# A change to a kernel

A Trainium2 kernel in Tile for eight cores. Each change is traced through the code before it is run; then its result is given, and at the end why.

## The inputs

From the reference program:

~~~python
kernel_name = 'mk_seq_postln_d1_jaxref_r8_caba97'
~~~

The reference program's inputs, by name, type and shape, before any split over the cores:

~~~text
L0_attn_x: bfloat16 [8, 256, 128]
L0_attn_gamma: bfloat16 [128]
L0_attn_beta: bfloat16 [128]
L0_attn_w_qkv: bfloat16 [384, 128]
L0_ffn_wq: bfloat16 [128, 128]
L0_ffn_wk: bfloat16 [32, 128]
L0_ffn_wv: bfloat16 [32, 128]
L0_ffn_wo: bfloat16 [128, 128]
L0_ffn_q_gain: bfloat16 [16]
L0_ffn_k_gain: bfloat16 [4]
L0_ffn_fc_s1: bfloat16 [8, 128, 64]
L0_ffn_fc_s2: bfloat16 [8, 512, 64]
L0_ffn_fc_mix: bfloat16 [8, 512, 128]
L0_ffn_fc_logits: bfloat16 [8]
L0_ffn_pj_s1: bfloat16 [8, 512, 64]
L0_ffn_pj_s2: bfloat16 [8, 128, 64]
L0_ffn_pj_mix: bfloat16 [8, 128, 512]
L0_ffn_pj_logits: bfloat16 [8]
~~~

## The kernel

This version passes the check below.

~~~python
import math
import ml_dtypes
import numpy as np
import concourse.bass as bass
from concourse import mybir
from concourse.libnrt import PhysicalAddress, get_dma_mask_from_physical
BF = mybir.dt.bfloat16
F32 = mybir.dt.float32
U32 = mybir.dt.uint32
ALU = mybir.AluOpType
ACT = mybir.ActivationFunctionType
AX = mybir.AxisListType
ET = mybir.EngineType
LN_EPS = 1e-5
EPS = 1e-6
ISQ8 = 8.0 ** -0.5
def input_shard_spec():
    return {"L0_attn_x": (("core_a", "core_b", "hbm"), None, None)}
def _consts():
    p = np.arange(128)
    maskj = (((p[:, None] // 8) % 4) == np.arange(4)[None, :]).astype(np.float64)
    t = np.arange(256, dtype=np.float32)
    inv = 1.0 / 10000.0 ** (np.arange(0, 8, 2, dtype=np.float32) / 8)
    fr = np.outer(t, inv).astype(np.float32)
    cos, sin = np.cos(fr), np.sin(fr)
    cs = np.concatenate([cos, cos, sin, sin], axis=1)
    cs = cs.reshape(2, 128, 16).transpose(1, 0, 2).reshape(128, 32)
    cf = np.concatenate([cs, maskj], axis=1).astype(np.float32)
    return np.ascontiguousarray(cf)
def _bc(ap, pos, n):
    u = ap.unsqueeze(pos)
    shape = list(u.shape)
    shape[pos] = n
    return u.broadcast_to(shape)
def kernel(tc, ins, outs):
    nc = tc.nc
    out = outs[0]
    x = ins["L0_attn_x"]
    V, S, G, T, SP = nc.vector, nc.scalar, nc.gpsimd, nc.tensor, nc.sync
    cf_d = nc.inline_tensor(_consts(), name="cf_const")
    with (
        tc.sbuf_pool(name="sb", bufs=1) as sb,
        tc.psum_pool(name="pm", bufs=1) as pm,
    ):
        uid = [0]
        def st(shape, dt=BF, name=None):
            uid[0] += 1
            return sb.tile(shape, dt, name=f"{name or 't'}_{uid[0]}")
        BUFS = {"sc": 4, "mid": 2, "w": 1, "po": 1}
        def pt_(tag, shape, dt=F32):
            uid[0] += 1
            return pm.tile(shape, dt, name=f"{tag}_{uid[0]}", tag=tag, bufs=BUFS[tag])
        cf = st([128, 36], F32, "cf")
        xall = st([128, 2, 128], BF, "x")
        xt = [xall[:, t] for t in range(2)]
        wqkv = st([128, 3, 128], BF, "wqkv")
        w2n = st([128, 128], BF, "w2n")
        w2kv = st([64, 128], BF, "w2kv")
        won = st([128, 128], BF, "won")
        gb = st([128, 2], BF, "gb")
        gains = st([128, 20], BF, "gains")
        lg = st([128, 2, 8], BF, "lg")
        ident = st([128, 128], BF, "ident")[:]
        causal = st([128, 128], BF, "causal")[:]
        maskf = cf[:, 32:36]
        ln_eps = st([128, 1], F32, "eps")
        vaug = [st([128, 16, 9], BF, f"va{t}") for t in range(2)]
        vaug2 = [st([128, 4, 9], BF, f"vb{t}") for t in range(2)]
        qp = [st([128, 20, 32], BF, f"qp{t}") for t in range(2)]
        names = ("fc", "pj")
        nin = {"fc": 2, "pj": 8}
        nt_in = {"fc": 1, "pj": 4}
        nt_out = {"fc": 4, "pj": 1}
        S1 = {n: st([128, nt_in[n], 128], BF, f"s1{n}") for n in names}
        S2 = {n: [st([128, nt_out[n], 128], BF, f"s2{n}") for _ in range(2)] for n in names}
        WM = {n: [st([128, nt_out[n], nin[n] * 64], BF, f"wm{n}") for _ in range(2)] for n in names}
        D = [st([128, 24, 64], BF, f"D{k}") for k in range(2)]
        mine = st([128, 2, 128], BF, "mine")
        every = st([128, 8, 2, 128], BF, "every")
        with tc.manual_schedule(engines={ET.PE, ET.Activation, ET.DVE, ET.Pool, ET.SP}):
            SP.dma_start(xall[:], x[0].rearrange("(t p) e -> p t e", p=128))
            SP.dma_start(wqkv[:], ins["L0_attn_w_qkv"].rearrange("(c p) e -> p c e", p=128))
            for i, n in enumerate(("L0_ffn_fc_logits", "L0_ffn_pj_logits")):
                SP.dma_start(lg[:, i, :], _bc(ins[n][:], 0, 128))
            SP.dma_start(cf[:], cf_d[:, :])
            S.dma_start(gb[:, 0:1], ins["L0_attn_gamma"][:].unsqueeze(1))
            S.dma_start(gb[:, 1:2], ins["L0_attn_beta"][:].unsqueeze(1))
            S.preload_act_table_set("natural_log_exp_and_others")
            G.memset(ident, 0.0)
            G.affine_select(out=ident, in_=ident, pattern=[[-1, 128]], compare_op=ALU.not_equal,
                            fill=1.0, base=0, channel_multiplier=1)
            G.dma_start(w2n[:], ins["L0_ffn_wq"][:, :])
            G.dma_start(w2kv[0:32, :], ins["L0_ffn_wk"][:, :])
            G.dma_start(w2kv[32:64, :], ins["L0_ffn_wv"][:, :])
            G.memset(causal, 1.0)
            G.affine_select(out=causal, in_=causal, pattern=[[1, 128]], compare_op=ALU.is_ge,
                            fill=0.0, base=0, channel_multiplier=-1)
            G.dma_start(gains[:, 0:16], _bc(ins["L0_ffn_q_gain"][:], 0, 128))
            G.dma_start(gains[:, 16:20], _bc(ins["L0_ffn_k_gain"][:], 0, 128))
            G.dma_start(won[:], ins["L0_ffn_wo"][:, :])
            V.memset(ln_eps[:], LN_EPS)
            for v in vaug + vaug2:
                V.memset(v[:], 1.0)
            for v in qp:
                V.memset(v[:], 0.0)
            for n in names:
                for k in range(2):
                    V.memset(S2[n][k][:], 0.0)
            mv1 = st([128, 2, 2], F32, "mv")
            bs1 = [st([128, 6], F32, "bs") for _ in range(2)]
            for t in range(2):
                V.bn_stats(bs1[t][:], xt[t])
            for t in range(2):
                V.bn_aggr(mv1[:, t], bs1[t][:])
            ln1 = st([128, 2], F32, "ln1")
            rs1 = st([128, 2], F32, "rs1")
            S.activation(ln1[:], mv1[:, :, 1], ACT.Ln, bias=ln_eps[:])
            S.activation(rs1[:], ln1[:], ACT.Exp, scale=-0.5)
            wT = st([128, 3, 128], BF, "wT")
            pw3 = pt_("w", [128, 3, 128], BF)
            for c in range(3):
                T.transpose(pw3[:, c, :], wqkv[:, c, :], ident)
            S.copy(wT[:], pw3[:])
            xn = [st([128, 128], BF, f"xn{t}") for t in range(2)]
            xnT = [st([128, 128], BF, f"xnT{t}") for t in range(2)]
            psx = [pt_("sc", [128, 128], BF) for _ in range(2)]
            for t in range(2):
                V.tensor_scalar(xn[t][:], xt[t], mv1[:, t, 0:1], rs1[:, t : t + 1], ALU.subtract, ALU.mult)
                T.transpose(psx[t][:], xn[t][:], ident)
            top = st([128, 2, 8], F32, "top")
            idx = st([128, 2, 8], U32, "idx")
            lgf = st([128, 2, 8], F32, "lgf")
            V.tensor_copy(lgf[:], lg[:])
            for t in range(2):
                V.tensor_scalar(xnT[t][:], psx[t][:], gb[:, 0:1], gb[:, 1:2], ALU.mult, ALU.add)
            for i in (1, 0):
                V.max(top[:, i, :], lgf[:, i, :])
            for i in (1, 0):
                V.max_index(idx[:, i, :], top[:, i, :], lgf[:, i, :])
            e2 = st([128, 2, 2], F32, "e2")
            V.tensor_tensor(e2[:], top[:, :, 0:2], _bc(top[:, :, 0], 2, 2), ALU.subtract)
            def vload(E, i, k):
                return E.value_load(idx[0:1, i, k : k + 1], min_val=0, max_val=7)
            def load_bank(i, k, r, parts):
                n = names[i]
                if "w" in parts:
                    SP.dma_start(
                        WM[n][k][:],
                        ins[f"L0_ffn_{n}_mix"][bass.ds(r, 1)].rearrange("b (t p) e -> p (b t) e", p=128),
                    )
                if "1" in parts:
                    SP.dma_start(
                        S1[n][:, :, bass.ts(k, 64)],
                        ins[f"L0_ffn_{n}_s1"][bass.ds(r, 1)].rearrange("b (t p) e -> p (b t) e", p=128),
                    )
                if "2" in parts:
                    s2v = ins[f"L0_ffn_{n}_s2"][bass.ds(r, 1)].rearrange("b (t a p) e -> a p (b t) e", a=2, p=64)
                    for a in range(2):
                        SP.dma_start(S2[n][k][64 * a : 64 * a + 64, :, bass.ts(a, 64)], s2v[a])
            rp = [vload(SP, 1, k) for k in range(2)]
            for k in range(2):
                load_bank(1, k, rp[k], "w")
            rf = [vload(SP, 0, k) for k in range(2)]
            for k in range(2):
                load_bank(0, k, rf[k], "w2")
            for k in range(2):
                load_bank(0, k, rf[k], "1")
            for k in range(2):
                load_bank(1, k, rp[k], "12")
            qbd = [st([128, 4, 128], BF, f"qbd{t}") for t in range(2)]
            kT = [st([128, 128], BF, f"kT{t}") for t in range(2)]
            pqa = [pt_("mid", [128, 2, 128]) for _ in range(2)]
            pqb = [pt_(("w", "po")[t], [128, 128]) for t in range(2)]
            pv_ = pt_("sc", [128, 2, 128])
            for t in range(2):
                T.matmul(pqa[t][:, 0, :], lhsT=wT[:, 0, :], rhs=xnT[t][:], start=True, stop=True)
                T.matmul(pqa[t][:, 1, :], lhsT=wT[:, 1, :], rhs=xnT[t][:], start=True, stop=True)
                T.matmul(pqb[t][:], lhsT=wT[:, 0, :], rhs=xnT[t][:], start=True, stop=True)
            for t in range(2):
                T.matmul(pv_[:, t, :], lhsT=xnT[t][:], rhs=wT[:, 2, :], start=True, stop=True)
            def qk_evac(t):
                V.tensor_tensor(qbd[t][:, 0:2], _bc(pqa[t][:, 0, :], 1, 2), _bc(maskf[:, 0:2], 2, 128), ALU.mult)
                for j in (2, 3):
                    S.activation(qbd[t][:, j, :], pqb[t][:], ACT.Copy, scale=maskf[:, j : j + 1])
                V.tensor_copy(kT[t][:], pqa[t][:, 1, :])
            def v_evac():
                for t in range(2):
                    V.tensor_copy(vaug[t][:, :, 0:8], pv_[:, t, :].rearrange("p (h d) -> p h d", d=8))
            qk2 = [st([128, 5, 128], BF, f"qk2{t}") for t in range(2)]
            q2 = [v[:, 0:4] for v in qk2]
            k2 = [v[:, 4] for v in qk2]
            x2T = [st([128, 128], BF, f"x2T{t}") for t in range(2)]
            po_all = pt_("po", [128, 2, 16, 9])
            half = [(0, 0, g) for g in range(4)] + [(1, 1, g) for g in range(4)] + [(1, 0, g) for g in range(4)]
            UN = [(a, t, kt, g) for a in range(2) for (t, kt, g) in half]
            sct, pt = {}, {}
            def score(n):
                a, t, kt, g = UN[n]
                K, q, k = ((32, qbd, kT), (8, q2, k2))[a]
                sct[n] = pt_("sc", [128, 4, 128])
                T.matmul(
                    sct[n][:], lhsT=k[kt][32 * g : 32 * g + K, :], rhs=q[t][32 * g : 32 * g + K, :, :],
                    start=True, stop=True, tile_position=(32 * g, 0),
                )
            def ex(n):
                pt[n] = st([128, 4, 128], BF, "p")
                S.activation(pt[n][:], sct[n][:], ACT.Exp, scale=ISQ8)
            def mask(n, E=V):
                if E is V:
                    V.tensor_tensor(pt[n][:], pt[n][:], _bc(causal, 1, 4), ALU.mult)
                else:
                    G.affine_select(
                        out=pt[n][:], in_=pt[n][:], pattern=[[0, 4], [1, 128]],
                        compare_op=ALU.is_ge, fill=0.0, base=0, channel_multiplier=-1,
                    )
            def pv(n):
                a, t, kt, g = UN[n]
                for j in range(4):
                    h = 4 * g + j
                    v = vaug2[kt][:, g, :] if a else vaug[kt][:, h, :]
                    ns = [n] if t == 0 else [n - 4, n]
                    for i, m in enumerate(ns):
                        mk = UN[m][2]
                        v = vaug2[mk][:, g, :] if a else vaug[mk][:, h, :]
                        T.matmul(
                            po_all[:, t, h, :], lhsT=pt[m][:, j, :], rhs=v,
                            start=(i == 0), stop=(i == len(ns) - 1),
                        )
            def norm(t):
                rc = st([128, 16], F32, "rc")
                V.reciprocal(rc[:], po_all[:, t, :, 8])
                o = st([128, 16, 8], BF, "o")
                V.tensor_tensor(o[:], po_all[:, t, :, 0:8], _bc(rc[:], 2, 8), ALU.mult)
                return o[:].rearrange("p h d -> p (h d)")
            wc = st([128, 352], BF, "wc")
            cx = {}
            cmean = st([128, 2], F32, "cm")
            def prep_wc_s():
                junk = st([128, 128], BF, "junk")
                for i, (w, n) in enumerate(((w2n, 128), (w2kv, 64))):
                    S.activation(junk[:n], w[:], ACT.Copy, scale=1.0 / 128, accum_out=cmean[:n, i : i + 1])
            def prep_wc_a():
                for i, (k, w, n) in enumerate((("q", w2n, 128), ("kv", w2kv, 64))):
                    cx[k] = st([128, 128], BF, "cw")
                    V.tensor_scalar(cx[k][:n], w[:], cmean[:n, i : i + 1], None, ALU.subtract)
            def prep_wc_b():
                pq = pt_("w", [128, 192], BF)
                T.transpose(pq[:, 0:128], cx["q"][:], ident)
                T.transpose(pq[:, 128:192], cx["kv"][:64], ident[:64, :64])
                cx["p"] = pq
            def prep_wc_c():
                pq = cx["p"]
                V.tensor_copy(
                    wc[:, 0:128].rearrange("p (j g d) -> p j g d", j=4, g=4),
                    pq[:, 0:128].rearrange("p (g j d) -> p j g d", j=4, g=4),
                )
                V.tensor_copy(wc[:, 128:160], pq[:, 128:160])
                V.tensor_copy(wc[:, 320:352], pq[:, 160:192])
            def prep_wc_r():
                wv_ = wc[:, 0:160].rearrange("p (s h d) -> p s h d", h=2, d=4)
                wr_ = wc[:, 160:320].rearrange("p (s h d) -> p s h d", h=2, d=4)
                G.tensor_copy(wr_[:, :, 0, :], wv_[:, :, 1, :])
                G.tensor_scalar(wr_[:, :, 1, :], wv_[:, :, 0, :], -1.0, None, ALU.mult)
            tab = [st([128, 2, 20, 8], F32, "tab") for _ in range(2)]
            gsg = st([128, 20], F32, "gsg")
            def prep_tab(t):
                if t == 0:
                    G.tensor_copy(
                        gsg[:, 0:16].rearrange("p (j g) -> p j g", j=4),
                        gains[:, 0:16].rearrange("p (g j) -> p j g", j=4),
                    )
                    G.tensor_copy(gsg[:, 16:20], gains[:, 16:20])
                for i in range(2):
                    G.tensor_tensor(
                        tab[t][:, i], _bc(gsg[:], 2, 8),
                        _bc(cf[:, t * 16 + i * 8 : t * 16 + i * 8 + 8], 1, 20), ALU.mult,
                    )
            cc_ = st([128, 3], F32, "cc")
            def coef_b():
                sm = st([128, 2], F32, "sm")
                ii = st([128, 2], U32, "ii")
                V.tensor_reduce(sm[:], e2[:], AX.X, ALU.add)
                V.tensor_scalar(ii[:], idx[:, 0, 0:2], 1, None, ALU.bitwise_and)
                V.reciprocal(sm[:], sm[:])
                odd = st([128, 2], F32, "odd")
                ccol = st([128, 2], F32, "ccol")
                for k in range(2):
                    pk = slice(64 * k, 64 * k + 64)
                    V.tensor_tensor(ccol[pk, :], e2[pk, :, k], sm[pk, :], ALU.mult)
                    V.tensor_copy(odd[pk, 1:2], ii[pk, k : k + 1])
                V.tensor_tensor(cc_[:, 1:2], odd[:, 1:2], ccol[:, 0:1], ALU.mult)
                V.tensor_tensor(cc_[:, 0:1], ccol[:, 0:1], cc_[:, 1:2], ALU.subtract)
                V.tensor_copy(cc_[:, 2:3], ccol[:, 1:2])
            def evac(E, dst, src):
                (V.tensor_copy if E is V else S.copy)(dst, src)
            woT = st([128, 128], BF, "woT")
            A = [st([128, 128], BF, f"A{d}") for d in range(2)]
            T2f = st([128, 2, 512], BF, "T2f")
            Wfc = st([128, 512], BF, "Wfc")
            WoFc = st([128, 512], BF, "WoFc")
            s1T = st([128, 512], BF, "s1T")
            T2p = st([128, 8, 128], BF, "T2p")
            Wpj = st([128, 4, 128], BF, "Wpj")
            wp = {}
            def roll(k, h):
                if h == 0:
                    wp["r", k] = vload(G, 1, k)
                src = WM["pj"][k][:, 0].rearrange("p (d g) -> p g d", g=8)
                G.tensor_copy(D[k][:, bass.ds((16, 8)[h] - wp["r", k], 8), :], src)
            def wo_pe():
                wp["wo"] = pt_("w", [128, 128], BF)
                T.transpose(wp["wo"][:], won[:], ident)
            def a_pe():
                wp["a"] = pt_("w", [128, 128], BF)
                T.transpose(wp["a"][:], S1["fc"][:, 0, :], ident)
            def a_ev(E):
                for d in range(2):
                    V.tensor_scalar(A[d][:], wp["a"][:], cc_[:, d : d + 1], None, ALU.mult)
            def t2f_pe(g, ts=range(4)):
                if ts[0] == 0:
                    wp["t", g] = pt_("w", [128, 512])
                p2 = wp["t", g]
                for t in ts:
                    for k in range(2):
                        T.matmul(
                            p2[64 * k : 64 * k + 64, bass.ts(t, 128)],
                            lhsT=WM["fc"][k][:, t, :].rearrange("p (d g) -> p g d", g=2)[:, g, :],
                            rhs=S2["fc"][k][:, t, :], start=True, stop=True, tile_position=(0, 64 * k),
                        )
            def wfc_pe():
                wp["f"] = pt_("w", [128, 512])
                for d in range(2):
                    for g in range(2):
                        T.matmul(
                            wp["f"][64 * g : 64 * g + 64, :], lhsT=A[d][:, bass.ts(g, 64)],
                            rhs=T2f[:, (g + d) % 2, :], start=(d == 0), stop=(d == 1), tile_position=(0, 64 * g),
                        )
            def wofc_pe():
                wp["of"] = pt_("w", [128, 512])
                T.matmul(wp["of"][:], lhsT=won[:], rhs=Wfc[:], start=True, stop=True)
            def s1p_pe():
                wp["s1"] = pt_("w", [128, 512], BF)
                for t in range(4):
                    T.transpose(wp["s1"][:, bass.ts(t, 128)], S1["pj"][:, t, :], ident)
            def s1p_ev():
                V.tensor_scalar(s1T[:], wp["s1"][:], cc_[:, 2:3], None, ALU.mult)
            def t2p_pe(h):
                p2 = wp["p", h] = pt_("w", [128, 4, 128])
                for g in range(4):
                    for k in range(2):
                        T.matmul(
                            p2[64 * k : 64 * k + 64, g, :], lhsT=D[k][:, 8 + 4 * h + g, :],
                            rhs=S2["pj"][k][:, 0, :], start=True, stop=True, tile_position=(0, 64 * k),
                        )
            def wpj_pe():
                pw = wp["pj"] = pt_("w", [128, 4, 128])
                for g in range(8):
                    T.matmul(
                        pw[64 * (g % 2) : 64 * (g % 2) + 64, g // 2, :],
                        lhsT=s1T[:, bass.ts(g, 64)], rhs=T2p[:, g, :], start=True, stop=True,
                        tile_position=(0, 64 * (g % 2)),
                    )
            c = [dict(), dict()]
            def ch_T0(t):
                c[t]["ps"] = pt_("mid", [128, 128])
                T.matmul(c[t]["ps"][:], lhsT=xt[t], rhs=ident, start=True, stop=False)
            def ch_T1(t):
                T.matmul(c[t]["ps"][:], lhsT=c[t]["o"], rhs=ident, start=False, stop=True)
            def ch_y(t, E):
                yT = c[t]["yT"] = st([128, 128], BF, "yT")
                y = c[t]["y"] = st([128, 128], BF, "y")
                if E is V:
                    evac(V, yT[:], c[t]["ps"][:])
                V.tensor_tensor(y[:], c[t]["o"], xt[t], ALU.add)
                if E is not V:
                    evac(E, yT[:], c[t]["ps"][:])
                bs = st([128, 6], F32, "bs")
                mv = c[t]["mv"] = st([128, 2], F32, "mv")
                V.bn_stats(bs[:], y[:])
                V.bn_aggr(mv[:], bs[:])
            def ch_pp(t):
                c[t]["pa"] = pt_("mid", [128, 160])
                T.matmul(c[t]["pa"][:], lhsT=c[t]["yT"][:], rhs=wc[:, 0:160], start=True, stop=True)
                c[t]["pp"] = pt_("mid", [128, 352])
                T.matmul(c[t]["pp"][:], lhsT=c[t]["yT"][:], rhs=wc[:], start=True, stop=True)
            def ch_u(t):
                ms = c[t]["ms"] = st([128, 22], F32, "ms")
                u1 = c[t]["u1"] = st([128, 1], F32, "u1")
                v = c[t]["mv"][:, 1:2]
                V.tensor_scalar(u1[:], v, EPS * (1 + EPS), EPS * EPS * LN_EPS, ALU.mult, ALU.add)
                V.tensor_scalar(ms[:, 20:21], v, 1 - EPS * EPS, EPS * LN_EPS * (1 - EPS), ALU.mult, ALU.add)
                V.tensor_scalar(ms[:, 21:22], v, 1 - EPS * (1 + EPS), LN_EPS * (1 - EPS * EPS), ALU.mult, ALU.add)
            def p3(ap):
                return ap.rearrange("p (s d) -> p s d", d=8)
            def ch_sq(t):
                c[t]["sq"] = st([128, 20, 8], F32, "sq")
                S.activation(c[t]["sq"][:], p3(c[t]["pa"][:]), ACT.Square, scale=ISQ8)
            def ch_t1(t):
                c[t]["t1"] = st([128, 20, 8], F32, "t1")
                V.tensor_tensor(c[t]["t1"][:], p3(c[t]["pp"][:, 0:160]), tab[t][:, 0], ALU.mult)
            def ch_red(t):
                V.tensor_reduce(c[t]["ms"][:, 0:20], c[t]["sq"][:], AX.X, ALU.add)
            def ch_ln(t):
                rr = c[t]["rr"] = st([128, 22], F32, "rr")
                S.activation(rr[:], c[t]["ms"][:], ACT.Ln, bias=c[t]["u1"][:])
            def ch_exp(t):
                rr = c[t]["rr"]
                S.activation(rr[:], rr[:], ACT.Exp, scale=-0.5)
            def ch_t2(t):
                t2 = st([128, 20, 8], F32, "t2")
                V.tensor_tensor(t2[:], p3(c[t]["pp"][:, 160:320]), tab[t][:, 1], ALU.mult)
                V.tensor_tensor(c[t]["t1"][:], c[t]["t1"][:], t2[:], ALU.add)
            def ch_qp(t):
                V.tensor_tensor(qp[t][:, :, 0:8], c[t]["t1"][:], _bc(c[t]["rr"][:, 0:20], 2, 8), ALU.mult)
            def ch_vb(t):
                V.tensor_scalar(vaug2[t][:, :, 0:8], p3(c[t]["pp"][:, 320:352]),
                                c[t]["rr"][:, 20:21], None, ALU.mult)
            def ch_tr(t):
                p = c[t]["pt"] = pt_("mid", [128, 5, 128], BF)
                for s in (4, 0, 1, 2, 3):
                    T.transpose(p[:, s, :], qp[t][:, 4 * s : 4 * s + 4, :].rearrange("p a b -> p (a b)"), ident)
            def ch_ev(t):
                p = c[t]["pt"]
                V.tensor_copy(qk2[t][:], p[:])
            def x2_a(t):
                xx = c[t]["xx"] = st([128, 128], BF, "x2")
                V.tensor_scalar(xx[:], c[t]["y"][:], c[t]["mv"][:, 0:1], c[t]["rr"][:, 21:22],
                                ALU.subtract, ALU.mult)
            def x2_b(t):
                c[t]["px"] = pt_("w", [128, 128], BF)
                T.transpose(c[t]["px"][:], c[t]["xx"][:], ident)
            def x2_c(t):
                V.tensor_copy(x2T[t][:], c[t]["px"][:])
            f = [dict(), dict()]
            def f_T(t):
                f[t]["ps"] = pt_("w", [128, 128], BF)
                T.transpose(f[t]["ps"][:], f[t]["o"], ident)
                f[t]["yT"] = st([128, 128], BF, "y2T")
                V.tensor_copy(f[t]["yT"][:], f[t]["ps"][:])
            def f_h(t):
                yT = f[t]["yT"]
                if t:
                    pa, pb = pt_("sc", [128, 2, 128]), pt_("sc", [128, 2, 128])
                    f[t]["ph"] = (pa[:], pb[:])
                    dst = [pa[:, 0], pa[:, 1], pb[:, 0], pb[:, 1]]
                    f[t]["px"] = pt_("sc", [128, 128])
                    f[t]["pj"] = pt_("mid", [128, 128])
                else:
                    pa = pt_("mid", [128, 4, 128])
                    f[t]["ph"] = (pa[:],)
                    dst = [pa[:, i] for i in range(4)]
                    f[t]["px"] = pt_("mid", [128, 128])
                px = f[t]["px"]
                for i in range(4):
                    cs = bass.ts(i, 128)
                    T.matmul(dst[i], lhsT=Wfc[:, cs], rhs=x2T[t][:], start=True, stop=False)
                    T.matmul(dst[i], lhsT=WoFc[:, cs], rhs=yT[:], start=False, stop=True)
                T.matmul(px[:], lhsT=x2T[t][:], rhs=ident, start=True, stop=False)
                T.matmul(px[:], lhsT=yT[:], rhs=woT[:], start=False, stop=True)
            def f_r(t):
                ph, px = f[t]["ph"], f[t]["px"]
                hs = f[t]["hs"] = st([128, 4, 128], BF, "hs")
                hr = st([128, 4, 128], BF, "hr")
                n = 2 if t else 4
                V.tensor_scalar(hr[:, 0:n], ph[0], 0.0, None, ALU.max)
                V.tensor_tensor(hs[:, 0:n], hr[:, 0:n], hr[:, 0:n], ALU.mult)
                if t:
                    S.activation(hr[:, 2:4], ph[1], ACT.Relu)
                    S.activation(hs[:, 2:4], hr[:, 2:4], ACT.Square)
                ss = f[t]["ss"] = st([128, 1], F32, "ss")
                sqj = st([128, 128], F32, "sqj")
                x3 = f[t]["x3"] = st([128, 128], F32, "x3")
                S.activation(sqj[:], px[:], ACT.Square, accum_out=ss[:])
                S.copy(x3[:], px[:])
                V.tensor_scalar(ss[:], ss[:], 1.0 / 128, EPS, ALU.mult, ALU.add)
                V.reciprocal(ss[:], ss[:])
            def f_p(t):
                if t == 0:
                    f[t]["pj"] = pt_("mid", [128, 128])
                pj, hs = f[t]["pj"], f[t]["hs"]
                for i in range(4):
                    T.matmul(pj[:], lhsT=hs[:, i, :], rhs=Wpj[:, i, :], start=(i == 0), stop=(i == 3))
                x4 = f[t]["x4"] = st([128, 128], F32, "x4")
                V.scalar_tensor_tensor(x4[:], pj[:], f[t]["ss"][:], f[t]["x3"][:], ALU.mult, ALU.add)
                bs = st([128, 6], F32, "bs")
                mv = f[t]["mv"] = st([128, 2], F32, "mv")
                V.bn_stats(bs[:], x4[:])
                V.bn_aggr(mv[:], bs[:])
            def f_n(t):
                rs = st([128, 2], F32, "rs")
                mv = f[t]["mv"]
                S.activation(rs[:, 0:1], mv[:, 1:2], ACT.Ln, bias=ln_eps[:])
                S.activation(rs[:, 1:2], rs[:, 0:1], ACT.Exp, scale=-0.5)
                V.tensor_scalar(mine[:, t, :], f[t]["x4"][:], mv[:, 0:1], rs[:, 1:2], ALU.subtract, ALU.mult)
            prep_wc_s()
            S.activation(e2[:], e2[:], ACT.Exp)
            prep_wc_a()
            qk_evac(0)
            qk_evac(1)
            v_evac()
            prep_wc_b()
            prep_wc_c()
            for n in range(4):
                score(n)
            prep_tab(0)
            prep_wc_r()
            ch_T0(0)
            wo_pe()
            coef_b()
            ex(0); ex(1)
            mask(0); mask(1)
            score(4); score(5); pv(0); pv(1)
            ex(2); mask(2); ex(3); mask(3)
            evac(V, woT[:], wp["wo"][:])
            score(6); score(7); pv(2); pv(3)
            ex(4); mask(4, G); ex(5); mask(5, G)
            c[0]["o"] = norm(0)
            score(8); score(9); ch_T1(0)
            ex(6); mask(6, G); ex(7); mask(7, G)
            prep_tab(1); roll(0, 0); roll(0, 1); roll(1, 0); roll(1, 1)
            ch_y(0, V)
            score(10); score(11)
            ch_pp(0)
            ex(8); ch_u(0)
            ex(9); ch_sq(0); ch_t1(0); ch_red(0)
            pv(8); pv(9)
            ex(10); ch_ln(0); ch_t2(0); a_pe(); a_ev(V); pv(10)
            t2f_pe(0)
            ex(11); ch_exp(0); evac(S, T2f[:, 0], wp["t", 0][:])
            ch_qp(0); ch_vb(0)
            pv(11); ch_T0(1)
            c[1]["o"] = norm(1)
            ch_tr(0)
            ch_T1(1)
            t2f_pe(1, (0, 1))
            ch_ev(0)
            ch_y(1, S)
            ch_pp(1)
            for n in range(12, 16):
                score(n)
            t2f_pe(1, (2, 3))
            ch_u(1)
            ch_sq(1); ch_t1(1); ch_red(1)
            ex(12); ch_ln(1); ch_t2(1); mask(12)
            ex(13); ch_exp(1); mask(13); ch_qp(1);
            evac(S, T2f[:, 1], wp["t", 1][:])
            ch_vb(1); ex(14); mask(14); ex(15)
            wfc_pe()
            ch_tr(1)
            ch_ev(1)
            mask(15)
            pv(12); pv(13); pv(14); pv(15)
            for n in range(16, 20):
                score(n)
            evac(S, Wfc[:], wp["f"][:])
            f[0]["o"] = norm(0)
            wofc_pe()
            x2_a(0); evac(V, WoFc[:], wp["of"][:])
            x2_b(0); x2_c(0)
            f_T(0)
            s1p_pe(); s1p_ev()
            ex(16); mask(16, G); ex(17); mask(17, G)
            score(20); score(21)
            f_h(0)
            x2_a(1)
            t2p_pe(0)
            evac(V, T2p[:, 0:4], wp["p", 0][:])
            ex(18); mask(18, G); ex(19); mask(19, G)
            score(22); score(23)
            t2p_pe(1)
            evac(V, T2p[:, 4:8], wp["p", 1][:])
            ex(20); ex(21); f_r(0)
            wpj_pe()
            evac(V, Wpj[:], wp["pj"][:])
            pv(20); pv(21)
            x2_b(1); x2_c(1)
            ex(22); pv(22); ex(23); pv(23)
            f[1]["o"] = norm(1)
            f_p(0)
            f_T(1)
            f_h(1)
            f_n(0)
            f_r(1)
            f_p(1)
            f_n(1)
        with tc.collective(replica_groups=[list(range(8))], shared_outs=[every[:]], sems=1) as cc:
            (recv,) = cc.sems
            for arm in tc.SwitchCoreId([ET.Pool, ET.SP, ET.Activation], n=512):
                rank = arm.logical % 8
                base = arm.pa.phys - arm.pa.pnc
                peers = {}
                for q in range(8):
                    pa = PhysicalAddress.from_phys(base + q, node_id=arm.pa.node_id)
                    peers[pa.to_logical() % 8] = pa
                if rank:
                    dst = peers[0]
                    mask = get_dma_mask_from_physical(arm.pa.phys, dst.phys)
                    cc.remote_dma(
                        every[:, rank], mine[:], remote_sem=recv, pid=dst.pnc,
                        routing_id=dst.rid, dma_engine_mask=mask,
                    )
                else:
                    inc = sum(
                        bin(get_dma_mask_from_physical(peers[r].phys, arm.pa.phys)).count("1")
                        for r in range(1, 8)
                    )
                    cc.wait_entry_barrier(synchronizes=[every[:]])
                    SP.dma_start(out[0].rearrange("(t p) e -> p t e", p=128), mine[:])
                    cc.wait_inc(recv, inc, acquire=[every[:]])
                    for t, E in enumerate((SP, S)):
                        E.dma_start(
                            out[1:8, 128 * t : 128 * t + 128, :].rearrange("r p e -> p r e"),
                            every[:, 1:8, t, :],
                        )
~~~

## The check

Each version is built for the chip and then run in the instruction-level simulator with its race detector on. The run must end, and the outputs must be finite and agree with the reference within bounds. A version can fail by a data race, a semaphore race, a deadlock, NaN or inf, wrong values, a read of memory that it has not written, or a refusal by the build. The simulator fills memory that was never written with NaN and refuses most reads of bytes that still belong to an earlier tile. Tile gives a tile its slot at its first write; tiles of one tag take their slots in the order in which the code first writes them, while other ready work may be reordered; a deadlock over slots is found when the kernel is built.

## Change 1, to the kernel above

~~~diff
--- before.py
+++ after.py
@@ -74,15 +74,15 @@
         S1 = {n: st([128, nt_in[n], 128], BF, f"s1{n}") for n in names}
         S2 = {n: [st([128, nt_out[n], 128], BF, f"s2{n}") for _ in range(2)] for n in names}
         WM = {n: [st([128, nt_out[n], nin[n] * 64], BF, f"wm{n}") for _ in range(2)] for n in names}
-        D = [st([128, 24, 64], BF, f"D{k}") for k in range(2)]
+        S2n = [st([128, 4, 64], BF, "s2n") for _ in range(2)]
         mine = st([128, 2, 128], BF, "mine")
         every = st([128, 8, 2, 128], BF, "every")
         with tc.manual_schedule(engines={ET.PE, ET.Activation, ET.DVE, ET.Pool, ET.SP}):
             SP.dma_start(xall[:], x[0].rearrange("(t p) e -> p t e", p=128))
             SP.dma_start(wqkv[:], ins["L0_attn_w_qkv"].rearrange("(c p) e -> p c e", p=128))
+            SP.dma_start(cf[:], cf_d[:, :])
             for i, n in enumerate(("L0_ffn_fc_logits", "L0_ffn_pj_logits")):
-                SP.dma_start(lg[:, i, :], _bc(ins[n][:], 0, 128))
-            SP.dma_start(cf[:], cf_d[:, :])
+                G.dma_start(lg[:, i, :], _bc(ins[n][:], 0, 128))
             S.dma_start(gb[:, 0:1], ins["L0_attn_gamma"][:].unsqueeze(1))
             S.dma_start(gb[:, 1:2], ins["L0_attn_beta"][:].unsqueeze(1))
             S.preload_act_table_set("natural_log_exp_and_others")
@@ -103,9 +103,6 @@
                 V.memset(v[:], 1.0)
             for v in qp:
                 V.memset(v[:], 0.0)
-            for n in names:
-                for k in range(2):
-                    V.memset(S2[n][k][:], 0.0)
             mv1 = st([128, 2, 2], F32, "mv")
             bs1 = [st([128, 6], F32, "bs") for _ in range(2)]
             for t in range(2):
@@ -121,24 +118,24 @@
             for c in range(3):
                 T.transpose(pw3[:, c, :], wqkv[:, c, :], ident)
             S.copy(wT[:], pw3[:])
+            top = st([128, 2, 8], F32, "top")
+            idx = st([128, 2, 8], U32, "idx")
+            lgf = st([128, 2, 8], F32, "lgf")
+            V.tensor_copy(lgf[:], lg[:])
+            for i in (1, 0):
+                V.max(top[:, i, :], lgf[:, i, :])
+            for i in (1, 0):
+                V.max_index(idx[:, i, :], top[:, i, :], lgf[:, i, :])
+            e2 = st([128, 2, 2], F32, "e2")
+            V.tensor_tensor(e2[:], top[:, :, 0:2], _bc(top[:, :, 0], 2, 2), ALU.subtract)
             xn = [st([128, 128], BF, f"xn{t}") for t in range(2)]
             xnT = [st([128, 128], BF, f"xnT{t}") for t in range(2)]
             psx = [pt_("sc", [128, 128], BF) for _ in range(2)]
             for t in range(2):
                 V.tensor_scalar(xn[t][:], xt[t], mv1[:, t, 0:1], rs1[:, t : t + 1], ALU.subtract, ALU.mult)
                 T.transpose(psx[t][:], xn[t][:], ident)
-            top = st([128, 2, 8], F32, "top")
-            idx = st([128, 2, 8], U32, "idx")
-            lgf = st([128, 2, 8], F32, "lgf")
-            V.tensor_copy(lgf[:], lg[:])
             for t in range(2):
                 V.tensor_scalar(xnT[t][:], psx[t][:], gb[:, 0:1], gb[:, 1:2], ALU.mult, ALU.add)
-            for i in (1, 0):
-                V.max(top[:, i, :], lgf[:, i, :])
-            for i in (1, 0):
-                V.max_index(idx[:, i, :], top[:, i, :], lgf[:, i, :])
-            e2 = st([128, 2, 2], F32, "e2")
-            V.tensor_tensor(e2[:], top[:, :, 0:2], _bc(top[:, :, 0], 2, 2), ALU.subtract)
             def vload(E, i, k):
                 return E.value_load(idx[0:1, i, k : k + 1], min_val=0, max_val=7)
             def load_bank(i, k, r, parts):
@@ -154,19 +151,29 @@
                         ins[f"L0_ffn_{n}_s1"][bass.ds(r, 1)].rearrange("b (t p) e -> p (b t) e", p=128),
                     )
                 if "2" in parts:
-                    s2v = ins[f"L0_ffn_{n}_s2"][bass.ds(r, 1)].rearrange("b (t a p) e -> a p (b t) e", a=2, p=64)
-                    for a in range(2):
-                        SP.dma_start(S2[n][k][64 * a : 64 * a + 64, :, bass.ts(a, 64)], s2v[a])
+                    s2v = ins[f"L0_ffn_{n}_s2"][bass.ds(r, 1)].rearrange("b (t p) e -> p (b t) e", p=128)
+                    if n == "fc":
+                        SP.dma_start(S2n[k][:], s2v)
+                    else:
+                        SP.dma_start(S2[n][k][:].rearrange("p t (a e) -> p t a e", a=2), _bc(s2v, 2, 2))
             rp = [vload(SP, 1, k) for k in range(2)]
             for k in range(2):
-                load_bank(1, k, rp[k], "w")
+                load_bank(1, k, rp[k], "w2")
             rf = [vload(SP, 0, k) for k in range(2)]
             for k in range(2):
                 load_bank(0, k, rf[k], "w2")
             for k in range(2):
+                load_bank(1, k, rp[k], "1")
+            for k in range(2):
                 load_bank(0, k, rf[k], "1")
-            for k in range(2):
-                load_bank(1, k, rp[k], "12")
+            def s2_diag(n):
+                for k in range(2):
+                    for a in range(2):
+                        pa = slice(64 * a, 64 * a + 64)
+                        if n == "fc":
+                            G.tensor_copy(S2[n][k][pa, :, bass.ts(a, 64)], S2n[k][pa])
+                        else:
+                            G.memset(S2[n][k][pa, :, 64 - 64 * a : 128 - 64 * a], 0.0)
             qbd = [st([128, 4, 128], BF, f"qbd{t}") for t in range(2)]
             kT = [st([128, 128], BF, f"kT{t}") for t in range(2)]
             pqa = [pt_("mid", [128, 2, 128]) for _ in range(2)]
@@ -302,11 +309,15 @@
             T2p = st([128, 8, 128], BF, "T2p")
             Wpj = st([128, 4, 128], BF, "Wpj")
             wp = {}
-            def roll(k, h):
-                if h == 0:
-                    wp["r", k] = vload(G, 1, k)
-                src = WM["pj"][k][:, 0].rearrange("p (d g) -> p g d", g=8)
-                G.tensor_copy(D[k][:, bass.ds((16, 8)[h] - wp["r", k], 8), :], src)
+            T2x = st([128, 16, 128], BF, "T2x")
+            def t2p_ev(E, h):
+                evac(E, T2x[:, 4 * h : 4 * h + 4], wp["p", h][:])
+            def t2p_dbl(h):
+                G.tensor_copy(T2x[:, 8 + 4 * h : 12 + 4 * h], T2x[:, 4 * h : 4 * h + 4])
+            def t2p_roll():
+                for k in range(2):
+                    pk = slice(64 * k, 64 * k + 64)
+                    SP.dma_start(T2p[pk], T2x[pk, bass.ds(rp[k], 8), :])
             def wo_pe():
                 wp["wo"] = pt_("w", [128, 128], BF)
                 T.transpose(wp["wo"][:], won[:], ident)
@@ -316,9 +327,9 @@
             def a_ev(E):
                 for d in range(2):
                     V.tensor_scalar(A[d][:], wp["a"][:], cc_[:, d : d + 1], None, ALU.mult)
-            def t2f_pe(g, ts=range(4)):
+            def t2f_pe(g, ts=range(4), tag="w"):
                 if ts[0] == 0:
-                    wp["t", g] = pt_("w", [128, 512])
+                    wp["t", g] = pt_(tag, [128, 512])
                 p2 = wp["t", g]
                 for t in ts:
                     for k in range(2):
@@ -327,8 +338,8 @@
                             lhsT=WM["fc"][k][:, t, :].rearrange("p (d g) -> p g d", g=2)[:, g, :],
                             rhs=S2["fc"][k][:, t, :], start=True, stop=True, tile_position=(0, 64 * k),
                         )
-            def wfc_pe():
-                wp["f"] = pt_("w", [128, 512])
+            def wfc_pe(tag="w"):
+                wp["f"] = pt_(tag, [128, 512])
                 for d in range(2):
                     for g in range(2):
                         T.matmul(
@@ -338,8 +349,8 @@
             def wofc_pe():
                 wp["of"] = pt_("w", [128, 512])
                 T.matmul(wp["of"][:], lhsT=won[:], rhs=Wfc[:], start=True, stop=True)
-            def s1p_pe():
-                wp["s1"] = pt_("w", [128, 512], BF)
+            def s1p_pe(tag="w"):
+                wp["s1"] = pt_(tag, [128, 512], BF)
                 for t in range(4):
                     T.transpose(wp["s1"][:, bass.ts(t, 128)], S1["pj"][:, t, :], ident)
             def s1p_ev():
@@ -349,7 +360,7 @@
                 for g in range(4):
                     for k in range(2):
                         T.matmul(
-                            p2[64 * k : 64 * k + 64, g, :], lhsT=D[k][:, 8 + 4 * h + g, :],
+                            p2[64 * k : 64 * k + 64, g, :], lhsT=WM["pj"][k][:, 0, :].rearrange("p (d g) -> p g d", g=8)[:, 4 * h + g, :],
                             rhs=S2["pj"][k][:, 0, :], start=True, stop=True, tile_position=(0, 64 * k),
                         )
             def wpj_pe():
@@ -493,95 +504,96 @@
                 S.activation(rs[:, 1:2], rs[:, 0:1], ACT.Exp, scale=-0.5)
                 V.tensor_scalar(mine[:, t, :], f[t]["x4"][:], mv[:, 0:1], rs[:, 1:2], ALU.subtract, ALU.mult)
             prep_wc_s()
-            S.activation(e2[:], e2[:], ACT.Exp)
+            coef_b()
             prep_wc_a()
+            s2_diag("pj")
             qk_evac(0)
             qk_evac(1)
             v_evac()
             prep_wc_b()
-            prep_wc_c()
             for n in range(4):
                 score(n)
+            prep_wc_c()
             prep_tab(0)
             prep_wc_r()
+            s2_diag("fc")
+            prep_tab(1)
             ch_T0(0)
             wo_pe()
-            coef_b()
             ex(0); ex(1)
             mask(0); mask(1)
             score(4); score(5); pv(0); pv(1)
             ex(2); mask(2); ex(3); mask(3)
             evac(V, woT[:], wp["wo"][:])
             score(6); score(7); pv(2); pv(3)
+            t2p_pe(0)
             ex(4); mask(4, G); ex(5); mask(5, G)
             c[0]["o"] = norm(0)
             score(8); score(9); ch_T1(0)
+            t2p_ev(V, 0); t2p_dbl(0)
             ex(6); mask(6, G); ex(7); mask(7, G)
-            prep_tab(1); roll(0, 0); roll(0, 1); roll(1, 0); roll(1, 1)
             ch_y(0, V)
             score(10); score(11)
+            t2p_pe(1)
             ch_pp(0)
+            t2p_ev(V, 1); t2p_dbl(1); t2p_roll()
             ex(8); ch_u(0)
             ex(9); ch_sq(0); ch_t1(0); ch_red(0)
             pv(8); pv(9)
-            ex(10); ch_ln(0); ch_t2(0); a_pe(); a_ev(V); pv(10)
             t2f_pe(0)
+            ex(10); ch_ln(0); ch_t2(0); pv(10)
             ex(11); ch_exp(0); evac(S, T2f[:, 0], wp["t", 0][:])
+            pv(11); ch_T0(1)
             ch_qp(0); ch_vb(0)
-            pv(11); ch_T0(1)
             c[1]["o"] = norm(1)
+            t2f_pe(1)
+            evac(S, T2f[:, 1], wp["t", 1][:])
+            ch_T1(1)
             ch_tr(0)
-            ch_T1(1)
-            t2f_pe(1, (0, 1))
+            a_pe()
+            ch_y(1, S)
             ch_ev(0)
-            ch_y(1, S)
             ch_pp(1)
             for n in range(12, 16):
                 score(n)
-            t2f_pe(1, (2, 3))
+            a_ev(V)
             ch_u(1)
             ch_sq(1); ch_t1(1); ch_red(1)
-            ex(12); ch_ln(1); ch_t2(1); mask(12)
-            ex(13); ch_exp(1); mask(13); ch_qp(1);
-            evac(S, T2f[:, 1], wp["t", 1][:])
-            ch_vb(1); ex(14); mask(14); ex(15)
-            wfc_pe()
+            ex(12); ch_ln(1); ch_exp(1); ch_t2(1); ch_qp(1); mask(12); ch_vb(1)
+            s1p_pe()
+            ex(13); mask(13)
             ch_tr(1)
             ch_ev(1)
-            mask(15)
-            pv(12); pv(13); pv(14); pv(15)
+            ex(14); mask(14); ex(15); mask(15)
             for n in range(16, 20):
                 score(n)
-            evac(S, Wfc[:], wp["f"][:])
+            s1p_ev()
+            pv(12); pv(13); wfc_pe(); pv(14); pv(15)
+            ex(16); mask(16, G); ex(17); mask(17, G)
+            evac(V, Wfc[:], wp["f"][:])
             f[0]["o"] = norm(0)
+            score(20); score(21)
             wofc_pe()
             x2_a(0); evac(V, WoFc[:], wp["of"][:])
+            ex(18); mask(18, G); ex(19); mask(19, G)
             x2_b(0); x2_c(0)
+            score(22); score(23)
             f_T(0)
-            s1p_pe(); s1p_ev()
-            ex(16); mask(16, G); ex(17); mask(17, G)
-            score(20); score(21)
-            f_h(0)
             x2_a(1)
-            t2p_pe(0)
-            evac(V, T2p[:, 0:4], wp["p", 0][:])
-            ex(18); mask(18, G); ex(19); mask(19, G)
-            score(22); score(23)
-            t2p_pe(1)
-            evac(V, T2p[:, 4:8], wp["p", 1][:])
-            ex(20); ex(21); f_r(0)
             wpj_pe()
             evac(V, Wpj[:], wp["pj"][:])
-            pv(20); pv(21)
+            ex(20); ex(21); pv(20); pv(21)
+            f_h(0)
             x2_b(1); x2_c(1)
             ex(22); pv(22); ex(23); pv(23)
             f[1]["o"] = norm(1)
-            f_p(0)
             f_T(1)
             f_h(1)
+            f_r(0)
+            f_r(1)
+            f_p(0)
+            f_p(1)
             f_n(0)
-            f_r(1)
-            f_p(1)
             f_n(1)
         with tc.collective(replica_groups=[list(range(8))], shared_outs=[every[:]], sems=1) as cc:
             (recv,) = cc.sems
~~~

### Trace

1. The diff, hunk by hunk.
 - Allocation: `D` (2 × 24·64 bf16) goes; `S2n` (2 × [128,4,64] bf16) comes.
 - First DMAs: `cf` moves earlier on SP; the two `lg` loads move to the Pool queue.
 - The loop `V.memset(S2[n][k][:], 0.0)` over both names and both k is deleted.
 - Top-k chain (`lgf`, `top`, `idx`, `e2`) moves ahead of `xn`.
 - `load_bank` part "2": fc goes to `S2n[k]`, pj goes broadcast into both column halves of `S2["pj"][k]`; load order changes; `s2_diag` is new, on Pool.
 - `roll` is replaced by `T2x`, `t2p_ev`, `t2p_dbl` and `t2p_roll` (an SP DMA with register offset `rp[k]`).
 - `t2f_pe`, `wfc_pe` and `s1p_pe` get a `tag` defaulting to "w".
 - `t2p_pe` reads `WM["pj"]` directly instead of `D`.
 - The final schedule is reordered; `S.activation(e2[:], e2[:], ACT.Exp)` is replaced there by `coef_b()`.

2. Space. `D` gave back 2·24·64·2 = 6144 bytes per partition. `S2n` takes 2·4·64·2 = 1024 and `T2x` takes 16·128·2 = 4096. The total falls by 1024 bytes, so space closes.

3. First DMAs and top-k. `lg` is still fully written for i = 0, 1, now by `G.dma_start`, which has no cast. `lgf`, `top`, `idx` and `e2` each follow their producers, and Tile supplies the semaphores. `mv1` and `rs1` are still produced before `xn`. Closed.

4. The pj half of S2. The destination `S2[n][k][:].rearrange("p t (a e) -> p t a e", a=2)` is [128,1,2,64]. The source `_bc(s2v, 2, 2)` is [128,1,64] with a dimension of 2 put in at position 2, hence [128,1,2,64]. A source may repeat; each destination element is named once. All 128 columns are written. Then `G.memset(S2[n][k][pa, :, 64 - 64 * a : 128 - 64 * a], 0.0)` zeroes, for a=0, partitions 0–63 columns 64–127, and for a=1, partitions 64–127 columns 0–63. That is the block diagonal that the old memset plus two DMAs made. `s2_diag("pj")` precedes `t2p_pe(0)`. Closed.

5. The fc half of S2. Who writes `S2["fc"][k]`, of shape [128,4,128]?
 - The old version zeroed the whole tile; that loop covered `names = ("fc", "pj")` and is gone.
 - `load_bank(0, k, rf[k], "w2")` now writes `SP.dma_start(S2n[k][:], s2v)`, another tile.
 - `s2_diag("fc")` runs `G.tensor_copy(S2[n][k][pa, :, bass.ts(a, 64)], S2n[k][pa])`. For k=0, a=0 that is partitions 0–63, columns 0–63 of each of 4 t; for a=1, partitions 64–127, columns 64–127. k=1 is the same on the other tile.
 - The memset in `s2_diag` lies in the `else` branch, so fc never reaches it.
 
 What remains is partitions 0–63 columns 64–127 and partitions 64–127 columns 0–63, for all 4 t and both k. No printed line writes them.

6. Are those bytes read? `t2f_pe` uses `rhs=S2["fc"][k][:, t, :]`, all 128 partitions by 128 columns. First trip g=0, t=0, k=0: contraction over partitions 0–127, so output column 64 sums unwritten data from partitions 0–63 with data from 64–127. Middle trip t=2, k=0 and last trip g=1, t=3, k=1 read the same pattern. Could the operand be restricted by `tile_position=(0, 64 * k)`? No: that only names the column tile, and the contraction still starts at row 0 with 128 partitions. The simulator fills never-written memory with NaN, and half of each operand is such memory. Every column of `T2f` would be NaN. This is met at `t2f_pe(0)` on every schedule.

7. Roll by `T2x`. Old: `D` position 16−r+g and 8−r+g hold bank g, and rows 8+j are read, so slice j is bank (j+r) mod 8. New: `T2x[4h..4h+4]` holds the product for banks 0–7, `t2p_dbl` copies them to 8–15, and `T2x[pk, bass.ds(rp[k], 8), :]` takes r+j. With r=0 it reads 0–7; with r=7 it reads 7–14, inside 16. The two agree. `rp` was loaded on SP by `vload(SP, 1, k)`, the issuing engine. The Trainium skill allows SBUF as both ends of a DMA, with partitions in dim 0. Pool touches only SBUF in `t2p_dbl`, as required. Closed.

8. PSUM tag "w" (one slot). Order: `pw3`, `pqb[0]`, `pq`, `wo`, t2p 0, t2p 1, t2f 0, t2f 1, `a`, `s1`, `f`, `of`, x2 0, f_T 0, `pj`, x2 1, f_T 1. Each evacuation is written before the next first write: for example `a_ev(V)` before `s1p_pe()`, `s1p_ev()` before `wfc_pe()`, `evac(V, Wfc[:], ...)` before `wofc_pe()`. Closed.

9. Tag "mid" (two slots). `ch_T0(1)` takes the slot of `pa` after `ch_sq(0)`; `ch_tr(0)` that of `pp` after `ch_vb(0)`; `ch_pp(1)` follows `ch_y(1, S)` and `ch_ev(0)`. At the end `f_h(1)` calls `pt_("mid")` for `pj` before `f_r(0)`; does that block? A slot is given at the first write, which is in `f_p(1)`, after `f_r(0)` has read `ph` and `px` and after `f_p(0)`. No cycle.

10. Tag "sc" (four slots). `score(12)`–`score(15)` follow `ex(8)`–`ex(11)`; `score(16)`–`score(19)` follow `ex(15)`; `score(22)` follows `ex(18)`; `f_h(1)` needs three slots after `ex(20)`–`ex(23)`. Closed.

11. The softmax of the mixing weights. `e2` holds top minus maximum: 0 for k=0, −d for k=1. The only Exp on it was the deleted `S.activation(e2[:], e2[:], ACT.Exp)`, and the body of `coef_b` has none. Now `sm` = −d, its reciprocal −1/d, and `ccol` is 0 on partitions 0–63 and 1 on 64–127, instead of 1/(1+e^−d) and e^−d/(1+e^−d). This gives wrong mixing weights, a second fault, whose values matter only at the comparison of outputs.

12. Other dependencies. `prep_tab(1)` precedes `ch_t1(1)`; `ch_ln(1)`, `ch_exp(1)` precede `ch_qp(1)`; `Wpj` is evacuated before `f_p(0)`; `f[0]["o"]` precedes `f_T(0)`. `ch_T0(1)` and `ch_T1(1)` keep their accumulation in their own mid bank while `t2f_pe(1)` writes the w bank. Closed.

13. Weighing. Two faults stand. The missing Exp would only show as wrong values at the end. The off-diagonal blocks of `S2["fc"]` lose their only writer and are read by the first matmul of `t2f_pe(0)`, on every schedule and before any output. NaN would follow from that read, but the unwritten read is the first event. The forecast is a failure by reading never-written SBUF.

Verdict before the run: it reads memory that it has not written, or goes out of bounds (chance of passing: 2 in 100).

### Result

The version read memory that it had not written, or went out of bounds.

~~~text
concourse.bass_interp.WorkerFailure: Worker process crashed during simulation: 1 (exit code 1), 2 (exit code 1), 3 (exit code 1), 4 (exit code 1), 5 (exit code 1), 6 (exit code 1), 7 (exit code 1), 8 (exit code 1)
Worker 1 raised RuntimeError: Attempt to read data for sbuf tensor s2fc_21_120 (id: 26) accessed memory that's partially uninitialized
(The other workers' errors are in this exception's `raised`, and on stderr.)
~~~

## Trying a fix

Steps 5 and 6 found this fault: `s2fc_21_120` (id 26) is `S2["fc"][0]`, the twenty-first `st` tile, partly unwritten when `t2f_pe(0)` reads it. The `else:` in `s2_diag` must stop excluding fc from the zeroing. Step 11's missing Exp needs mending too.

~~~diff
--- before.py
+++ after.py
@@ -173,6 +173,5 @@
                         if n == "fc":
                             G.tensor_copy(S2[n][k][pa, :, bass.ts(a, 64)], S2n[k][pa])
-                        else:
-                            G.memset(S2[n][k][pa, :, 64 - 64 * a : 128 - 64 * a], 0.0)
+                        G.memset(S2[n][k][pa, :, 64 - 64 * a : 128 - 64 * a], 0.0)
             qbd = [st([128, 4, 128], BF, f"qbd{t}") for t in range(2)]
             kT = [st([128, 128], BF, f"kT{t}") for t in range(2)]
@@ -505,4 +504,5 @@
                 V.tensor_scalar(mine[:, t, :], f[t]["x4"][:], mv[:, 0:1], rs[:, 1:2], ALU.subtract, ALU.mult)
             prep_wc_s()
+            S.activation(e2[:], e2[:], ACT.Exp)
             coef_b()
             prep_wc_a()
~~~

Each fc tile now gets its two diagonal blocks by copy and its two other blocks by memset, all before `t2f_pe(0)`. The restored Exp precedes `coef_b()`, so the weights are softmax values again. No tile or slot is added; four Pool memsets and one activation are. The Exp waits only for the early top-k chain, so no cycle arises. The remaining risk is a fault hidden in the reordered schedule or in the roll by `T2x`. Chance of passing: 85 in 100.

The patched version passed the check.

The run confirms that the two hunks together suffice for this check; the patched version was not run on a chip. The zeroing cures the fault and keeps the piecewise writes and the roll by `T2x`, at the price of four more Pool memsets. No run tested the restored Exp alone. "The Exp waits only for the early top-k chain" is false: on the in-order Activation queue it also stands behind `prep_wc_s()`.

## Why change 1 failed

The rule comes from the stated check: a version can fail by a read of memory that it has not written, and a matmul such as those of `t2f_pe` reads the whole of its operand. Before the change the loop `V.memset(S2[n][k][:], 0.0)` wrote every element of these tiles, so the two diagonal loads had zeros around them.

The run of the change stopped before the outputs were compared, so the second fault rests on the code: softmax weights need the Exp before their sum and reciprocal.

A chip would be harmed too (not run): the matmul would sum whatever those SBUF bytes hold into `T2f`, so `T2f` would be wrong unless those bytes happened to be zero.

The trace in hindsight. Steps 5 and 6 decided it. Recounted, the space sum of step 2, the unwritten half and the roll index of step 7 hold. Step 6's "Every column of `T2f` would be NaN" also holds: each column of `rhs` has 64 unwritten rows.

Step 11's second fault, the lost Exp on `e2`, is real in the code. Its wrong values were not run: the read stopped the simulation first, and the patched version puts the Exp back. That version keeps the change's schedule, `S2n` and the roll by `T2x`, and it passed, which bears out the closings of steps 3, 4, 7 to 10 and 12.

To carry over. When a whole-tile memset is replaced by piecewise writes, list for each tile, and for each branch of the code that writes it, the blocks written, and compare them with the full extent that later instructions read.
